# A change to a kernel

A Trainium2 kernel in Tile. Each change is traced through the code before it is run; then its result is given, and at the end why.

## The kernel

This version passes the check below.

~~~python
from contextlib import ExitStack
import concourse.bass as bass
import concourse.tile as tile
from concourse import mybir
from concourse.bass import ts
from concourse.masks import make_identity
from concourse._compat import with_exitstack
F32 = mybir.dt.float32
FR = mybir.dt.float32r
BF = mybir.dt.bfloat16
I32 = mybir.dt.int32
AF = mybir.ActivationFunctionType
ALU = mybir.AluOpType
AX = mybir.AxisListType
PSUM = bass.MemoryType.PSUM
TB = 384
@with_exitstack
def xattn_moe_kernel(
    ctx: ExitStack,
    tc: tile.TileContext,
    x: bass.AP,
    context: bass.AP,
    w_q: bass.AP,
    w_k: bass.AP,
    w_v: bass.AP,
    w_o: bass.AP,
    b_o: bass.AP,
    gate: bass.AP,
    W1: bass.AP,
    b1: bass.AP,
    W2: bass.AP,
    b2: bass.AP,
    out: bass.AP,
):
    nc = tc.nc
    P = 128
    B, S, D = x.shape
    C = context.shape[2]
    INNER = w_q.shape[1]
    DH = 64
    E, _, H = W1.shape
    G = 4
    NG = B // G
    T = G * S
    ND = D // P
    CB = C - P
    NI = INNER // P
    NH = H // P
    SCALE = DH ** -0.5
    EPS = 1e-5
    NTOK = B * S
    AHEAD = 4 * TB
    REG = NTOK - 2 * T + AHEAD
    NB = (2 * NTOK + E * (TB - 1)) // TB
    NBU = 2 * NTOK // TB + E // 2
    NBA = 7
    NT = TB // P
    assert NB % 2 == NBU % 2 and AHEAD >= 2 * T + TB
    RW = D + E + 1
    TOK = D + E
    keep = ctx.enter_context(tc.tile_pool(name="keep", bufs=1))
    slots = nc.dram_tensor("slots", (E * REG + TB, RW), F32, kind="Internal").ap()
    ident = keep.tile([P, P], F32, name="ident")
    make_identity(nc, ident)
    b1T = keep.tile([P, NH, E], F32, name="b1T")
    free = keep.tile([P, E], F32, name="free")
    for e in range(E):
        nc.gpsimd.memset(free[:, e : e + 1], float(e * REG))
    empty = keep.tile([P, NT, RW], F32, name="empty")
    nc.gpsimd.memset(empty, 0.0)
    def empties():
        emptyi = keep.tile([P, NT], I32, name="emptyi")
        nc.gpsimd.iota(emptyi, pattern=[[1, NT]], base=NTOK, channel_multiplier=NT)
        nc.vector.tensor_copy(empty[:, :, TOK], emptyi)
        nc.sync.dma_start(out=slots[E * REG :].rearrange("(p i) d -> p i d", i=NT), in_=empty)
        nc.sync.dma_start(out=out[NTOK:].rearrange("(p i) d -> p i d", i=NT), in_=empty[:, :, 0:D])
    small = ctx.enter_context(tc.tile_pool(name="small", bufs=2))
    rows = ctx.enter_context(tc.tile_pool(name="rows", bufs=1))
    order = keep.tile([P, G, E], F32, name="order")
    for e in range(E):
        nc.gpsimd.memset(order[:, :, e : e + 1], float(E - e))
    ones = keep.tile([P, P], BF, name="ones")
    nc.vector.memset(ones, 1.0)
    tri = keep.tile([P, P], BF, name="tri")
    nc.gpsimd.affine_select(
        out=tri, in_=ones, pattern=[[1, P]], compare_op=ALU.is_gt, fill=0.0, base=0, channel_multiplier=-1
    )
    toki = keep.tile([P, NG * G], I32, name="toki")
    nc.gpsimd.iota(toki, pattern=[[P, NG * G]], base=0, channel_multiplier=1)
    tok = keep.tile([P, NG * G], F32, name="tok")
    nc.vector.tensor_copy(tok, toki)
    half = keep.tile([P, G], F32, name="half")
    nc.gpsimd.memset(half, -0.5)
    wg = keep.tile([P, ND, E], F32, name="wg")
    def layernorm(xs, dst, name):
        mv = small.tile([P, G, 2], F32, tag="mv", name=f"mv_{name}")
        for t in range(G):
            st = small.tile([P, 6], F32, tag="st", name=f"st_{name}_{t}")
            nc.vector.bn_stats(st, xs[:, t, :])
            nc.vector.bn_aggr(mv[:, t, :], st)
        rs = small.tile([P, G], F32, tag="rs", name=f"rs_{name}")
        nc.vector.tensor_scalar(rs, mv[:, :, 1], EPS, None, ALU.add)
        nc.gpsimd.tensor_tensor(rs, rs, half, ALU.pow)
        for t in range(G):
            last = nc.vector.tensor_scalar(
                dst[:, t, 0:D], xs[:, t, :], mv[:, t, 0:1], rs[:, t : t + 1], ALU.subtract, ALU.mult
            )
        return last
    def flat(p):
        return p.rearrange("p t s -> p (t s)")
    scaled = []
    def best(g, n, score):
        m = small.tile([P, G], F32, tag="m", name=f"m{n}_{g}")
        nc.vector.tensor_reduce(m, score, AX.X, ALU.max)
        key = small.tile([P, G, E], F32, tag="key", name=f"key{n}_{g}")
        nc.vector.tensor_tensor(key, score, m.unsqueeze(2).to_broadcast([P, G, E]), ALU.is_equal)
        nc.vector.tensor_tensor(key, key, order, ALU.mult)
        km = small.tile([P, G], F32, tag="km", name=f"km{n}_{g}")
        nc.vector.tensor_reduce(km, key, AX.X, ALU.max)
        hot = small.tile([P, G, E], F32, tag=f"hot{n}", name=f"hot{n}_{g}")
        nc.vector.tensor_tensor(hot, key, km.unsqueeze(2).to_broadcast([P, G, E]), ALU.is_equal)
        return hot
    def dispatch(g, xs):
        row = rows.tile([P, G, RW], F32, tag="row", name=f"row_{g}")
        with tc.issue_after(layernorm(xs, row, f"f{g}").ins):
            nc.vector.tensor_copy(row[:, :, TOK], tok[:, ts(g, G)])
        nc.scalar.dma_start(
            out=out[g * T : (g + 1) * T].rearrange("(t p) d -> p t d", p=P), in_=xs
        )
        yield
        nT = rows.tile([P, ND, T], F32, tag="nT", name=f"nT_{g}")
        for c in range(ND):
            pt = ps_tr.tile([P, G, P], F32, tag="tr", name=f"np_{g}_{c}")
            for t in range(G):
                nc.tensor.transpose(pt[:, t, :], row[:, t, ts(c, P)], ident)
            (nc.scalar.copy if c == 0 else nc.vector.tensor_copy)(nT[:, c], flat(pt))
        yield
        pg = ps_mm.tile([P, G, E], F32, tag="mm", name=f"pg_{g}")
        for t in range(G):
            for c in range(ND):
                nc.tensor.matmul(
                    pg[:, t, :], nT[:, c, ts(t, P)], wg[:, c, :], start=(c == 0), stop=(c == ND - 1)
                )
        yield
        m = small.tile([P, G], F32, tag="gm", name=f"gm_{g}")
        nc.vector.tensor_reduce(m, pg, AX.X, ALU.max)
        raw = small.tile([P, G, E], F32, tag="praw", name=f"praw_{g}")
        nc.vector.tensor_tensor(raw, pg, m.unsqueeze(2).to_broadcast([P, G, E]), ALU.subtract)
        nc.scalar.activation(raw, raw, AF.Exp)
        s = small.tile([P, G], F32, tag="gs", name=f"gs_{g}")
        nc.vector.tensor_reduce(s, raw, AX.X, ALU.add)
        nc.vector.reciprocal(s, s)
        nc.vector.tensor_tensor(raw, raw, s.unsqueeze(2).to_broadcast([P, G, E]), ALU.mult)
        hot1 = best(g, 1, raw)
        rest = small.tile([P, G, E], F32, tag="rest", name=f"rest_{g}")
        nc.vector.scalar_tensor_tensor(rest, hot1, -2.0, raw, ALU.mult, ALU.add)
        hot2 = best(g, 2, rest)
        both = small.tile([P, G + 1, E], BF, tag="both", name=f"both_{g}")
        nc.gpsimd.memset(both[:, G], 0.0)
        nc.vector.tensor_tensor(both[:, 0:G], hot1, hot2, ALU.add)
        for _ in range(2 if g == NG - 1 else 1):
            yield
        pr = ps_mm.tile([P, G + 1, E], F32, tag="mm", name=f"pr_{g}")
        nc.tensor.matmul(pr, tri, both, start=True, stop=False)
        for t in range(1, G + 1):
            last = t == G
            nc.tensor.matmul(pr[:, t:, :], ones, both[:, : G + 1 - t, :], start=False, stop=last)
        slot = small.tile([P, G, E], F32, tag="slot", name=f"slot_{g}")
        nc.vector.tensor_tensor(
            slot, pr[:, 0:G, :], free.unsqueeze(1).to_broadcast([P, G, E]), ALU.add
        )
        nc.vector.tensor_tensor(free, pr[:, G, :], free, ALU.add)
        nc.vector.tensor_tensor(raw, raw, both[:, 0:G], ALU.mult)
        nc.vector.tensor_reduce(s, raw, AX.X, ALU.add)
        nc.vector.tensor_scalar(s, s, 1e-12, None, ALU.max)
        nc.vector.reciprocal(s, s)
        nc.vector.tensor_tensor(
            row[:, :, D : D + E], raw, s.unsqueeze(2).to_broadcast([P, G, E]), ALU.mult
        )
        yield
        sel = small.tile([P, 2, G], F32, tag="sel", name=f"sel_{g}")
        for n, hot in ((0, hot1), (1, hot2)):
            nc.vector.tensor_tensor(hot, hot, slot, ALU.mult)
            nc.vector.tensor_reduce(sel[:, n, :], hot, AX.X, ALU.add)
        idx = small.tile([P, 2, G], I32, tag="idx", name=f"idx_{g}")
        nc.vector.tensor_copy(idx, sel)
        for k in range(2 * G):
            if k in (2, 5) or g == NG - 1:
                yield
            t, n = divmod(k, 2)
            with tc.issue_after(scaled[-1]):
                d = nc.gpsimd.indirect_dma_start(
                    out=slots,
                    out_offset=bass.IndirectOffsetOnAxis(ap=idx[:, n, t : t + 1], axis=0),
                    in_=row[:, t, :],
                    in_offset=None,
                )
            tc.add_to_no_dep_group("dispatch", d.ins)
            tc.declare_no_dep(d.ins, group="dispatch", reason="each token and choice has its own slot")
            if g >= NG - 2:
                tc.add_to_no_dep_group("last", d.ins)
    ps_mm = ctx.enter_context(tc.tile_pool(name="ps_mm", bufs=4, space=PSUM))
    ps_tr = ctx.enter_context(tc.tile_pool(name="ps_tr", bufs=2, space=PSUM))
    NK = -(-NTOK // TB)
    def numbered(meta, pattern, base, name):
        i = meta.tile([P] + [n for _, n in pattern], I32, tag="numbers", name=f"{name}i")
        nc.gpsimd.iota(i, pattern=pattern, base=base, channel_multiplier=0)
        f = meta.tile([P] + [n for _, n in pattern], F32, name=name)
        nc.vector.tensor_copy(f, i)
        return f
    def schedule(meta, n, count, begin, name):
        cum = meta.tile([P, E + 1], F32, name=f"cum{name}")
        nc.vector.memset(cum[:, 0:1], 0.0)
        nc.vector.tensor_copy(cum[:, 1:], count)
        for e in range(1, E):
            nc.vector.tensor_tensor(cum[:, e + 1 : e + 2], cum[:, e + 1 : e + 2], cum[:, e : e + 1], ALU.add)
        blk = numbered(meta, [[1, n], [0, E + 1]], 0, f"blk{name}")
        ge = meta.tile([P, n, E + 1], F32, name=f"ge{name}")
        nc.vector.tensor_tensor(ge, blk, cum.unsqueeze(1).to_broadcast([P, n, E + 1]), ALU.is_ge)
        hot = meta.tile([P, n, E], F32, name=f"hot{name}")
        nc.vector.tensor_tensor(hot, ge[:, :, 0:E], ge[:, :, 1:], ALU.subtract)
        shift = meta.tile([P, E], F32, name=f"shift{name}")
        nc.vector.scalar_tensor_tensor(shift, cum[:, 0:E], -float(TB), begin, ALU.mult, ALU.add)
        first = meta.tile([P, n, E], F32, name=f"first{name}")
        nc.vector.scalar_tensor_tensor(
            first, blk[:, :, 0:E], float(TB), shift.unsqueeze(1).to_broadcast([P, n, E]), ALU.mult, ALU.add
        )
        nc.vector.tensor_tensor(first, first, hot, ALU.mult)
        nos = meta.tile([P, 2, n], F32, name=f"nos{name}")
        nc.vector.tensor_reduce(nos[:, 0, :], first, AX.X, ALU.add)
        nc.vector.scalar_tensor_tensor(
            nos[:, 0, :], ge[:, :, E], float(E * REG), nos[:, 0, :], ALU.mult, ALU.add
        )
        nc.vector.tensor_reduce(nos[:, 1, :], ge[:, :, 1:E], AX.X, ALU.add)
        nosi = meta.tile([P, 2, n], I32, name=f"nosi{name}")
        nc.vector.tensor_copy(nosi, nos)
        return hot, nosi
    def multiples(meta, base, op, name):
        lim = numbered(meta, [[REG, E], [TB, NK]], base, f"lim{name}")
        nc.vector.tensor_tensor(lim, lim, free.unsqueeze(2).to_broadcast([P, E, NK]), op)
        count = meta.tile([P, E], F32, name=f"count{name}")
        nc.vector.tensor_reduce(count, lim, AX.X, ALU.add)
        return count
    plan = {}
    def prefill():
        freei = keep.tile([P, E], I32, name="freei")
        nc.vector.tensor_copy(freei, free)
        for e in range(E):
            r = nc.sync.value_load(freei[0:1, e : e + 1], min_val=e * REG, max_val=e * REG + NTOK - 2 * T)
            d = nc.sync.dma_start(
                out=slots[bass.ds(r, AHEAD), :].rearrange("(n p i) d -> p n (i d)", i=NT, p=P),
                in_=empty.rearrange("p i d -> p (i d)").unsqueeze(1).to_broadcast([P, AHEAD // TB, NT * RW]),
            )
            tc.add_to_no_dep_group("fill", d.ins)
            tc.declare_no_dep(d.ins, group="fill", reason="each expert has its own region")
    def rest(meta):
        done = meta.tile([P, E], F32, name="done")
        nc.vector.tensor_reduce(done, plan["A"][0].rearrange("p n e -> p e n"), AX.X, ALU.add)
        count = multiples(meta, 0, ALU.is_lt, "B")
        total = meta.tile([P, 1], F32, name="total")
        nc.vector.tensor_reduce(total, count, AX.X, ALU.add)
        plan["used"] = meta.tile([P, 1], I32, name="used")
        nc.vector.tensor_copy(plan["used"], total)
        nc.vector.tensor_tensor(count, count, done, ALU.subtract)
        begin = meta.tile([P, E], F32, name="begin")
        nc.vector.scalar_tensor_tensor(begin, done, float(TB), plan["start"], ALU.mult, ALU.add)
        plan["B"] = schedule(meta, NB - NBA, count, begin, "B")
    def of(b, what):
        hot, nosi = plan["A" if b < NBA else "B"]
        return (hot if what == "hot" else nosi), (b if b < NBA else b - NBA)
    behind = []
    def numbers(b):
        nosi, k = of(b, "nosi")
        r = nc.sync.value_load(nosi[0:1, 0, k : k + 1], min_val=0, max_val=E * REG)
        e = nc.sync.value_load(nosi[0:1, 1, k : k + 1], min_val=0, max_val=E - 1)
        return r, e
    def fetch(b):
        with tc.issue_after(behind[-1]) if behind else ExitStack():
            r, e = numbers(b)
        w1 = wpool.tile([P, ND, H], F32, tag="w1", name=f"w1_{b}")
        nc.sync.dma_start(
            out=w1,
            in_=W1[bass.ds(e, 1)].rearrange("o (c p) h -> p (o c) h", p=P),
        )
        xb = bpool.tile([P, NT, RW], F32, tag="xb", name=f"xb_{b}")
        d = nc.sync.dma_start(out=xb, in_=slots[bass.ds(r, TB), :].rearrange("(p i) d -> p i d", i=NT))
        if b < NBA:
            tc.declare_no_dep(d.ins, group="last", reason="full blocks end before the last groups' slots")
        behind.append(d.ins)
        return xb, w1, e
    def fetch_second(b, e):
        w2 = wpool.tile([P, NH, D], F32, tag="w2", name=f"w2_{b}")
        nc.sync.dma_start(
            out=w2,
            in_=W2[bass.ds(e, 1)].rearrange("o (c p) d -> p (o c) d", p=P),
        )
        bb = wpool.tile([P, D], F32, tag="bb", name=f"bb_{b}", bufs=3)
        nc.sync.dma_start(out=bb, in_=b2[bass.ds(e, 1)].rearrange("o d -> (o d)").partition_broadcast(P))
        return w2, bb
    def split(hi, lo, src):
        nc.scalar.copy(hi, src)
        nc.vector.tensor_tensor(lo, src, hi.bitcast(F32), ALU.subtract)
    def prepare_first(b, xb, w1):
        x_hi = bpool.tile([P, ND, TB], FR, tag="x_hi", name=f"bx_hi_{b}")
        x_lo = bpool.tile([P, ND, TB], FR, tag="x_lo", name=f"bx_lo_{b}")
        w_hi = wpool.tile([P, ND, H], FR, tag="w1_hi", name=f"w1_hi_{b}")
        w_lo = wpool.tile([P, ND, H], FR, tag="w1_lo", name=f"w1_lo_{b}")
        bias = bpool.tile([P, NH], F32, tag="bias", name=f"bias_{b}")
        gt = bpool.tile([P, NT], F32, tag="gt", bufs=4, name=f"gt_{b}")
        tk = bpool.tile([P, NT], I32, tag="tk", bufs=4, name=f"tk_{b}")
        def parts():
            for c in range(ND):
                pt = ps_tr.tile([P, TB], F32, tag="tr", name=f"bxp_{b}_{c}")
                for t in range(NT):
                    nc.tensor.transpose(pt[:, ts(t, P)], xb[:, t, ts(c, P)], ident)
                split(x_hi[:, c], x_lo[:, c], pt)
                split(w_hi[:, c], w_lo[:, c], w1[:, c])
                if c == 0:
                    hot, k = of(b, "hot")
                    bs = bpool.tile([P, NH, E], F32, tag="bs", name=f"bs_{b}")
                    nc.vector.tensor_tensor(
                        bs, b1T, hot[:, k].unsqueeze(1).to_broadcast([P, NH, E]), ALU.mult
                    )
                    nc.vector.tensor_reduce(bias, bs, AX.X, ALU.add)
                if c == 1:
                    hot, k = of(b, "hot")
                    gs = bpool.tile([P, NT, E], F32, tag="gs", name=f"gs_{b}")
                    nc.vector.tensor_tensor(
                        gs, xb[:, :, D : D + E], hot[:, k].unsqueeze(1).to_broadcast([P, NT, E]), ALU.mult
                    )
                    nc.vector.tensor_reduce(gt, gs, AX.X, ALU.add)
                    nc.vector.tensor_copy(tk, xb[:, :, TOK])
                yield
        return (x_hi, x_lo, w_hi, w_lo, bias), (gt, tk), parts()
    def prepare_second(b, w2):
        w_hi = wpool.tile([P, NH, D], FR, tag="w2_hi", name=f"w2_hi_{b}")
        w_lo = wpool.tile([P, NH, D], FR, tag="w2_lo", name=f"w2_lo_{b}")
        def parts():
            for c in range(ND):
                half = ts(c, NH // ND)
                split(w_hi[:, half], w_lo[:, half], w2[:, half])
                yield
        return (w_hi, w_lo), parts()
    def first_layer(b, n, x_hi, x_lo, w_hi, w_lo, bias):
        ph = ps_mm.tile([P, TB], F32, tag="mm", name=f"ph_{b}_{n}")
        for c in range(ND):
            terms = [(w_hi, x_hi), (w_hi, x_lo), (w_lo, x_hi)]
            for k, (w, a) in enumerate(terms):
                nc.tensor.matmul(
                    ph, w[:, c, ts(n, P)], a[:, c], start=(c + k == 0), stop=(c == ND - 1 and k == 2)
                )
        h = hp.tile([P, TB], F32, tag="h", name=f"h_{b}_{n}")
        nc.scalar.activation(h, ph, AF.Relu, bias=bias[:, n : n + 1])
        h_hi = hp.tile([P, TB], FR, tag=f"h_hi{n}", name=f"h_hi_{b}_{n}")
        nc.scalar.activation(h_hi, ph, AF.Relu, bias=bias[:, n : n + 1])
        h_lo = hp.tile([P, TB], FR, tag=f"h_lo{n}", name=f"h_lo_{b}_{n}")
        nc.vector.tensor_tensor(h_lo, h, h_hi.bitcast(F32), ALU.subtract)
        return h_hi, h_lo
    def second_layer(b, t, hs, bb, w_hi, w_lo, gt, tk):
        y = bpool.tile([P, D], F32, tag="y", name=f"y_{b}_{t}", bufs=3)
        pool, tag = (ps_y, "y") if t < 2 else (ps_mm, "mm")
        py = pool.tile([P, D], F32, tag=tag, name=f"py_{b}_{t}")
        for n in range(NH):
            h_hi, h_lo = hs[n]
            terms = [(h_hi, w_hi), (h_hi, w_lo), (h_lo, w_hi)]
            for k, (a, w) in enumerate(terms):
                nc.tensor.matmul(
                    py, a[:, ts(t, P)], w[:, n], start=(n + k == 0), stop=(n == NH - 1 and k == 2)
                )
        nc.vector.tensor_tensor(y, py, bb, ALU.add)
        nc.gpsimd.tensor_tensor(y, y, gt[:, t : t + 1].to_broadcast([P, D]), ALU.mult)
        d = nc.gpsimd.indirect_dma_start(
            out=out,
            out_offset=bass.IndirectOffsetOnAxis(ap=tk[:, t : t + 1], axis=0),
            in_=y,
            in_offset=None,
            compute_op=ALU.add,
        )
        tc.add_to_no_dep_group(f"combine{b}", d.ins)
        tc.declare_no_dep(d.ins, group=f"combine{b}", reason="an expert has a token once")
    def experts(begin, end):
        behind.clear()
        got = {b: fetch(b) for b in range(begin, begin + 2)}
        w2, bb = fetch_second(begin, got[begin][2])
        first, gated, parts = prepare_first(begin, *got[begin][:2])
        yield
        for _ in parts:
            yield
        pend = None
        for b in range(begin, end):
            got.pop(b)
            if b + 2 < end:
                got[b + 2] = fetch(b + 2)
            second, parts2 = prepare_second(b, w2)
            if b + 1 < end:
                following, gated2, parts = prepare_first(b + 1, *got[b + 1][:2])
            hs = []
            for n in range(NH):
                hs.append(first_layer(b, n, *first))
                next(parts if n < ND else parts2, None)
                if pend is not None and n > 0:
                    second_layer(pend[0], n - 1, *pend[1:])
                yield
            pend = (b, hs, bb) + second + gated
            if b + 1 < end:
                w2, bb = fetch_second(b + 1, got[b + 1][2])
            first, gated = following, gated2
        for t in range(NT):
            second_layer(pend[0], t, *pend[1:])
    with ExitStack() as ctx1:
        const = ctx1.enter_context(tc.tile_pool(name="const", bufs=1))
        xpool = ctx1.enter_context(tc.tile_pool(name="xpool", bufs=2))
        one = ctx1.enter_context(tc.tile_pool(name="one", bufs=1))
        two = ctx1.enter_context(tc.tile_pool(name="two", bufs=2))
        early = ctx1.enter_context(ExitStack())
        inputs = early.enter_context(tc.tile_pool(name="inputs", bufs=1, side="right"))
        inputs2 = early.enter_context(tc.tile_pool(name="inputs2", bufs=2, side="right"))
        ps_sc = early.enter_context(tc.tile_pool(name="ps_sc", bufs=1, space=PSUM))
        def load_x(g):
            xs = xpool.tile([P, G, D], F32, tag="x", name=f"x_{g}")
            nc.sync.dma_start(out=xs, in_=x[g * G : (g + 1) * G].rearrange("b p d -> p b d"))
            return xs
        def load_context(g):
            cs = inputs.tile([P, G, 2 * P], F32, tag="ctx", name=f"ctx_{g}")
            src = context[g * G : (g + 1) * G].rearrange("b p d -> p b d")
            nc.sync.dma_start(out=cs[:, :, 0:C], in_=src)
            nc.sync.dma_start(out=cs[:, :, C : C + CB], in_=src[:, :, P:C])
            return cs
        def halves(dst_hi, dst_lo, src, scale=1.0):
            nc.scalar.mul(dst_hi, src, scale)
            nc.vector.scalar_tensor_tensor(dst_lo, src, scale, dst_hi.bitcast(F32), ALU.mult, ALU.subtract)
        def weights(n, parts, scale=1.0):
            hi = inputs.tile([P, 2, INNER], FR, name=f"w{n}_hi")
            lo = inputs.tile([P, 2, INNER], FR, name=f"w{n}_lo")
            def columns():
                for k in range(2):
                    cols = ts(k, INNER // 2)
                    raw = two.tile([P, 2, INNER // 2], F32, tag="at", bufs=3, name=f"w{n}_{k}")
                    for r, c, src in parts:
                        nc.sync.dma_start(out=raw[r, c], in_=src[:, cols])
                    yield
                    halves(hi[:, :, cols], lo[:, :, cols], raw, scale)
                    yield
            return (hi, lo), columns()
        def query_weights():
            return weights("q", [(slice(0, P), c, w_q[ts(c, P)]) for c in range(ND)], SCALE)
        def context_weights(n, w):
            lower, upper = slice(0, CB), slice(CB, P)
            return weights(n, [(slice(0, P), 0, w[0:P]), (lower, 1, w[P:C]), (upper, 1, w[P:C])])
        def output_weights():
            hi = const.tile([P, NI, D], FR, name="wo_hi")
            lo = const.tile([P, NI, D], FR, name="wo_lo")
            wov = w_o.rearrange("(c p) n -> p c n", p=P)
            for c in range(2):
                raw = two.tile([P, NI // 2, D], F32, tag="at", bufs=3, name=f"wo_{c}")
                nc.sync.dma_start(out=raw, in_=wov[:, ts(c, NI // 2)])
                halves(hi[:, ts(c, NI // 2)], lo[:, ts(c, NI // 2)], raw)
            return hi, lo
        def first_bias():
            b1r = const.tile([E * NH, P], F32, name="b1r")
            nc.sync.dma_start(out=b1r, in_=b1.rearrange("e (c p) -> (e c) p", p=P))
            b1p = ps_mm.tile([P, E, NH], F32, tag="mm", name="b1p")
            nc.tensor.transpose(b1p.rearrange("p e n -> p (e n)"), b1r, ident[: E * NH, : E * NH])
            nc.vector.tensor_copy(b1T, b1p.rearrange("p e n -> p n e"))
        keys = []
        for n in range(2):
            pair = []
            for s_ in ("hi", "lo"):
                k = inputs.tile([P, G, 2, S], FR, name=f"k_{s_}{n}")
                nc.gpsimd.memset(k.bitcast(F32), 0.0)
                pair.append(k)
            keys.append(pair)
        def context_side(g):
            cs = cin.pop(g)
            pt = ps_tr.tile([P, G, P], F32, tag="tr", name=f"cap_{g}")
            for t in range(G):
                nc.tensor.transpose(pt[:, t, :], cs[:, t, 0:P], ident)
            a_hi = inputs2.tile([P, T], FR, tag="ca_hi", name=f"ca_hi_{g}")
            nc.scalar.copy(a_hi, flat(pt))
            a_lo = inputs2.tile([P, T], FR, tag="ca_lo", name=f"ca_lo_{g}")
            nc.vector.tensor_tensor(a_lo, flat(pt), a_hi.bitcast(F32), ALU.subtract)
            pt = ps_tr.tile([P, G, P], F32, tag="tr", name=f"cbp_{g}")
            for t in range(G):
                nc.tensor.transpose(pt[:, t, :], cs[:, t, P : 2 * P], ident)
            b = inputs2.tile([P, T], FR, tag="cb", name=f"cb_{g}")
            nc.scalar.copy(b, flat(pt))
            nc.vector.tensor_tensor(b[CB:P], flat(pt)[CB:P], b.bitcast(F32)[CB:P], ALU.subtract)
            return a_hi, a_lo, b
        def normalised(g):
            xn = inputs.tile([P, G, D], F32, tag="xn", name=f"xn_{g}")
            layernorm(xin[g], xn, f"a{g}")
            return xn
        def add_bias(g):
            with tc.issue_after(scaled[-1]):
                nc.gpsimd.tensor_tensor(xin[g], xin[g], bo.unsqueeze(1).to_broadcast([P, G, D]), ALU.add)
        def query_side(g, xn):
            hi = inputs.tile([P, ND, T], FR, tag="x_hi", name=f"x_hi_{g}")
            lo = inputs.tile([P, ND, T], FR, tag="x_lo", name=f"x_lo_{g}")
            def parts():
                for c in range(ND):
                    pt = ps_tr.tile([P, G, P], F32, tag="tr", name=f"xp_{g}_{c}")
                    for t in range(G):
                        nc.tensor.transpose(pt[:, t, :], xn[:, t, ts(c, P)], ident)
                    nc.scalar.copy(hi[:, c], flat(pt))
                    nc.vector.tensor_tensor(lo[:, c], flat(pt), hi[:, c].bitcast(F32), ALU.subtract)
                    yield
            return (hi, lo), parts()
        def context_terms(c, w, cols_c, cols_w):
            a_hi, a_lo, b = c
            hi, lo = w
            return [
                (a_hi[:, cols_c], hi[:, 0, cols_w]),
                (a_lo[:, cols_c], hi[:, 0, cols_w]),
                (a_hi[:, cols_c], lo[:, 0, cols_w]),
                (b[:, cols_c], hi[:, 1, cols_w]),
                (b[0:CB, cols_c], lo[0:CB, 1, cols_w]),
            ]
        def values(g, n, t, c):
            u = n * G + t
            v = one.tile([P, 512], F32, tag=f"v{n}{t}", name=f"v_{g}_{n}_{t}")
            pv = ps_mm.tile([P, 512], F32, tag="mm", name=f"pv_{g}_{u}")
            terms = context_terms(c, wv, ts(t, P), ts(n, 512))
            for k, (a, w) in enumerate(terms):
                nc.tensor.matmul(pv, a, w, start=(k == 0), stop=(k == len(terms) - 1))
            if t % 2 == 0:
                nc.vector.tensor_copy(v, pv)
            else:
                nc.scalar.copy(v, pv)
            vs[n, t] = v
        def project_queries(g, i, xT):
            hi, lo = xT
            pq = ps_mm.tile([P, T], F32, tag="mm", name=f"pq_{g}_{i}")
            terms = []
            for k in range(ND):
                terms += [
                    (wq_hi[:, k, ts(i, P)], hi[:, k]),
                    (wq_hi[:, k, ts(i, P)], lo[:, k]),
                    (wq_lo[:, k, ts(i, P)], hi[:, k]),
                ]
            for k, (w, a) in enumerate(terms):
                nc.tensor.matmul(pq, w, a, start=(k == 0), stop=(k == len(terms) - 1))
            q_hi = inputs2.tile([P, T], FR, tag="q_hi", name=f"q_hi_{g}_{i}")
            nc.scalar.copy(q_hi, pq)
            q_lo = inputs2.tile([P, T], FR, tag="q_lo", name=f"q_lo_{g}_{i}")
            nc.vector.tensor_tensor(q_lo, pq, q_hi.bitcast(F32), ALU.subtract)
            return q_hi, q_lo
        def project_keys(g, i, c):
            pk = ps_mm.tile([P, T], F32, tag="mm", name=f"pk_{g}_{i}")
            terms = context_terms(c, wk, slice(0, T), ts(i, P))
            for k, (a, w) in enumerate(terms):
                nc.tensor.matmul(pk, w, a, start=(k == 0), stop=(k == len(terms) - 1))
            k_hi, k_lo = keys[i % 2]
            pkt = pk.rearrange("p (t k) -> p t k", k=S)
            for h in range(2):
                r = ts(h, DH)
                nc.scalar.copy(k_hi[r, :, h, :], pkt[r])
            for h in range(2):
                r = ts(h, DH)
                nc.vector.tensor_tensor(k_lo[r, :, h, :], pkt[r], k_hi.bitcast(F32)[r, :, h, :], ALU.subtract)
            return k_hi, k_lo
        def projections(g, i):
            return project_queries(g, i, xT[g]) + project_keys(g, i, cT[g])
        def scores(g, i, q_hi, q_lo, k_hi, k_lo):
            sc = ps_sc.tile([P, G, 2, S], F32, tag="sc", name=f"sc_{g}_{i}")
            for t in range(G):
                terms = [(q_hi, k_hi), (q_hi, k_lo), (q_lo, k_hi)]
                for n, (q, k) in enumerate(terms):
                    nc.tensor.matmul(
                        sc[:, t].rearrange("p h k -> p (h k)"),
                        q[:, ts(t, P)],
                        k[:, t].rearrange("p h k -> p (h k)"),
                        start=(n == 0),
                        stop=(n == 2),
                    )
            scf = sc.rearrange("p t h k -> p (t h) k")
            mx = small.tile([P, 2 * G], F32, tag="mx", name=f"mx_{g}_{i}")
            nc.vector.tensor_reduce(mx, scf, AX.X, ALU.max, negate=True)
            at = two.tile([P, 2 * G, S], F32, tag="at", bufs=3, name=f"at_{g}_{i}")
            for k in range(2 * G):
                nc.scalar.activation(at[:, k, :], scf[:, k, :], AF.Exp, bias=mx[:, k : k + 1])
            sm = small.tile([P, 2 * G], F32, tag="sm", name=f"sm_{g}_{i}")
            nc.vector.tensor_reduce(sm, at, AX.X, ALU.add)
            rc = small.tile([P, 2 * G], F32, tag="rc", name=f"rc_{g}_{i}")
            nc.vector.reciprocal(rc, sm)
            d = nc.gpsimd.tensor_tensor(at, at, rc.unsqueeze(2).to_broadcast([P, 2 * G, S]), ALU.mult)
            scaled.append(d.ins)
            return at
        def turn(g, i, at):
            aT = []
            for h in range(2):
                pt = ps_tr.tile([P, G, S], F32, tag="tr", name=f"atp_{g}_{i}_{h}")
                for t in range(G):
                    nc.tensor.transpose(pt[:, t, :], at[:, 2 * t + h, :], ident)
                a = two.tile([P, G, S], F32, tag="aT", name=f"aT_{g}_{i}_{h}")
                nc.scalar.copy(a, pt)
                aT.append(a)
            return aT
        def mix(g, i, aT):
            col = i * P % 512
            po = ps_mm.tile([P, T], F32, tag="mm", name=f"av_{g}_{i}")
            for t in range(G):
                for h in range(2):
                    nc.tensor.matmul(
                        po[ts(h, DH), ts(t, P)],
                        vs[i * P // 512, t][:, col + h * DH : col + (h + 1) * DH],
                        aT[h][:, t, :],
                        start=True,
                        stop=True,
                    )
            hi = one.tile([P, T], FR, tag=f"o_hi{i}", name=f"o_hi_{g}_{i}")
            nc.scalar.copy(hi, po)
            lo = one.tile([P, T], FR, tag=f"o_lo{i}", name=f"o_lo_{g}_{i}")
            nc.vector.tensor_tensor(lo, po, hi.bitcast(F32), ALU.subtract)
            return hi, lo
        outputs = {}
        def project(g, t, oT):
            po, first = outputs.pop((g, t), (None, 0))
            if po is None:
                po = ps_mm.tile([P, D], F32, tag="mm", name=f"po_{g}_{t}")
            for i in range(first, len(oT)):
                hi, lo = oT[i]
                terms = [(hi, wo_hi), (hi, wo_lo), (lo, wo_hi)]
                for k, (a, w) in enumerate(terms):
                    nc.tensor.matmul(
                        po, a[:, ts(t, P)], w[:, i], start=(i + k == 0), stop=(i == NI - 1 and k == 2)
                    )
            if len(oT) == NI:
                nc.vector.tensor_tensor(xin[g][:, t, :], po, xin[g][:, t, :], ALU.add)
            else:
                outputs[g, t] = po, len(oT)
        NJ = NG * NI
        cT, xT, vs, qk, at = {}, {}, {}, {}, {}
        wk, wk_parts = context_weights("k", w_k)
        wv, wv_parts = context_weights("v", w_v)
        (wq_hi, wq_lo), wq_parts = query_weights()
        with tc.manual_schedule():
            cin = {0: load_context(0)}
            next(wk_parts)
            next(wv_parts)
            xin = {0: load_x(0)}
            next(wq_parts)
            cT[0] = context_side(0)
            next(wk_parts)
            next(wv_parts)
            xn = normalised(0)
            ks = [project_keys(0, i, cT[0]) for i in range(2)]
            next(wq_parts)
            for t in range(G):
                values(0, 0, t, cT[0])
            xT[0], parts = query_side(0, xn)
            for _ in parts:
                pass
            for i in range(2):
                qk[i] = project_queries(0, i, xT[0]) + ks[i]
            bo = const.tile([P, D], F32, name="bo")
            nc.sync.dma_start(out=bo, in_=b_o.partition_broadcast(P))
        for parts in (wk_parts, wq_parts, wv_parts):
            for _ in parts:
                pass
        for i in range(2):
            at[i] = scores(0, i, *qk.pop(i))
        add_bias(0)
        qk[2] = projections(0, 2)
        wo_hi, wo_lo = output_weights()
        first_bias()
        nc.sync.dma_start(out=wg, in_=gate.rearrange("(c p) e -> p c e", p=P))
        empties()
        oT = []
        routing = None
        for j in range(NJ):
            g, i = divmod(j, NI)
            more = g + 1 < NG
            if j + 3 < NJ:
                g2, i2 = divmod(j + 3, NI)
                qk[j + 3] = projections(g2, i2)
            if not more and i == 6:
                project(g, 1, oT)
            aT = turn(g, i, at.pop(j))
            if not more and i >= 5:
                project(g, 0, oT)
            if j + 2 < NJ:
                at[j + 2] = scores(*divmod(j + 2, NI), *qk.pop(j + 2))
            if i == 4 and more:
                xT[g + 1], parts = query_side(g + 1, xn)
                next(parts)
            if i < G:
                values(g, 1, i, cT[g])
            elif more:
                values(g + 1, 0, i - G, cT[g + 1])
            if i == 1 and routing is not None:
                next(routing)
            oT.append(mix(g, i, aT))
            if i == 4 and more:
                next(parts)
            if more:
                if i == 0:
                    cin[g + 1] = load_context(g + 1)
                    xin[g + 1] = load_x(g + 1)
                elif i == 2:
                    cT[g + 1] = context_side(g + 1)
                elif i == 3:
                    add_bias(g + 1)
            if not more and i == 0:
                prefill()
                plan["start"] = numbered(keep, [[REG, E]], 0, "start")
                plan["A"] = schedule(keep, NBA, multiples(keep, TB, ALU.is_le, "A"), plan["start"], "A")
            if i != 1 and routing is not None:
                next(routing, None)
            if i == 1 and more:
                xn = normalised(g + 1)
            if i == NI - 1:
                for t in range(G):
                    project(g, t, oT)
                routing = dispatch(g, xin.pop(g))
                oT = []
            if not more and i == 5:
                early.close()
                wpool = ctx.enter_context(tc.tile_pool(name="wpool", bufs=2, side="right"))
                bpool = ctx.enter_context(tc.tile_pool(name="bpool", bufs=2, side="right"))
                hp = ctx.enter_context(tc.tile_pool(name="hp", bufs=2, side="right"))
                ps_y = ctx.enter_context(tc.tile_pool(name="ps_y", bufs=2, space=PSUM))
                work = experts(0, NBU)
                next(work)
            if not more and i > 5:
                next(work)
                next(work)
    meta = ctx.enter_context(tc.tile_pool(name="meta", bufs=1))
    for n, _ in enumerate(work):
        next(routing, None)
        if n == 6:
            rest(meta)
    used = nc.values_load(plan["used"][0:1, 0:1], min_val=0, max_val=NB)
    for b in range(NBU, NB, 2):
        with tc.If(used > b):
            for _ in experts(b, min(b + 2, NB)):
                pass
_INS = [
    "x", "ctx_768", "L0_xattn_w_q", "L0_xattn_w_k", "L0_xattn_w_v", "L0_xattn_w_o", "L0_xattn_b_o",
    "L0_ffn_gate", "L0_ffn_W1", "L0_ffn_b1", "L0_ffn_W2", "L0_ffn_b2",
]
def kernel(**inputs):
    import numpy as _np
    import concourse.bacc as _bacc
    import concourse.tile as _tile
    from concourse import mybir as _mybir
    from concourse.bass_utils import run_bass_kernel_spmd as _run
    nc = _bacc.Bacc("TRN2", target_bir_lowering=False, num_devices=1)
    arrays, args = {}, []
    for name in _INS:
        a = _np.ascontiguousarray(inputs[name])
        arrays[f"in_{name}_dram"] = a
        args.append(nc.dram_tensor(f"in_{name}_dram", a.shape, _mybir.dt.from_np(a.dtype), kind="ExternalInput").ap())
    b, s, d = inputs["x"].shape
    args.append(nc.dram_tensor("out_dram", (b * s + TB, d), _mybir.dt.float32, kind="ExternalOutput").ap())
    with _tile.TileContext(nc) as tc:
        xattn_moe_kernel(tc, *args)
    r = _run(nc, [arrays], core_ids=[0])
    return r.results[0]["out_dram"][: b * s].reshape(b, s, d)
~~~

## The check

Each version is built for the chip and then run in the instruction-level simulator with its race detector on. The run must end, and the outputs must be finite and agree with the reference within bounds. A version can fail by a data race, a semaphore race, a deadlock, NaN or inf, wrong values, a read of memory that it has not written, or a refusal by the build. The simulator fills memory that was never written with NaN and refuses most reads of bytes that still belong to an earlier tile. Tile gives a tile its slot at its first write; tiles of one tag take their slots in the order in which the code first writes them, while other ready work may be reordered; a deadlock over slots is found when the kernel is built. The race detector takes semaphore waits and drains, with what follows from them, as order. Queue order serves between TensorE's matmuls and transposes, except in the row-tile case below; on another engine it does not order a compute instruction's write after an earlier compute instruction's read, whatever the distance. It also counts as data races, when nothing orders them, two engines on one PSUM bank and 32-partition quadrant, reads included; two matmuls from different row tiles of one tiling mode into one bank and quadrant; and two Pool instructions in which different Q7 cores both read or both write the same 16 partitions, the cores being counted from each operand's start partition. A wait on an engine's compute instruction covers its earlier compute instructions. Most reads of SBUF or PSUM bytes last written under another tensor's name are refused, padding included.

## Change 1, to the kernel above

~~~diff
--- before.py
+++ after.py
@@ -85,13 +85,15 @@
     nc.gpsimd.affine_select(
         out=tri, in_=ones, pattern=[[1, P]], compare_op=ALU.is_gt, fill=0.0, base=0, channel_multiplier=-1
     )
-    toki = keep.tile([P, NG * G], I32, name="toki")
+    toki = rows.tile([P, NG * G], I32, tag="nT", name="toki")
     nc.gpsimd.iota(toki, pattern=[[P, NG * G]], base=0, channel_multiplier=1)
     tok = keep.tile([P, NG * G], F32, name="tok")
     nc.vector.tensor_copy(tok, toki)
     half = keep.tile([P, G], F32, name="half")
     nc.gpsimd.memset(half, -0.5)
-    wg = keep.tile([P, ND, E], F32, name="wg")
+    QP = P // 4
+    wg = keep.tile([P, ND, QP], F32, name="wg")
+    nc.gpsimd.memset(wg, 0.0)
     def layernorm(xs, dst, name):
         mv = small.tile([P, G, 2], F32, tag="mv", name=f"mv_{name}")
         for t in range(G):
@@ -135,17 +137,25 @@
                 nc.tensor.transpose(pt[:, t, :], row[:, t, ts(c, P)], ident)
             (nc.scalar.copy if c == 0 else nc.vector.tensor_copy)(nT[:, c], flat(pt))
         yield
-        pg = ps_mm.tile([P, G, E], F32, tag="mm", name=f"pg_{g}")
-        for t in range(G):
+        pl = ps_mm.tile([P, T // 2], F32, tag="mm", name=f"pl_{g}")
+        for h in range(2):
             for c in range(ND):
                 nc.tensor.matmul(
-                    pg[:, t, :], nT[:, c, ts(t, P)], wg[:, c, :], start=(c == 0), stop=(c == ND - 1)
+                    pl[ts(2 * h + c, QP)], wg[:, c], nT[:, c, ts(h, T // 2)], start=True, stop=True
                 )
+        lg = nT[:, 0, 0 : T // 2]
+        nc.scalar.copy(lg, pl)
         yield
+        pg = ps_mm.tile([P, G, ND, QP], F32, tag="mm", name=f"pg_{g}")
+        for t in range(G):
+            h, k = divmod(t, 2)
+            r = ts(h, P // 2)
+            nc.tensor.transpose(pg[:, t].rearrange("p c e -> p (c e)"), lg[r, ts(k, P)], ident[r, r])
+        raw = small.tile([P, G, E], F32, tag="praw", name=f"praw_{g}")
+        nc.vector.tensor_reduce(raw, pg[:, :, :, 0:E].rearrange("p t c e -> p t e c"), AX.X, ALU.add)
         m = small.tile([P, G], F32, tag="gm", name=f"gm_{g}")
-        nc.vector.tensor_reduce(m, pg, AX.X, ALU.max)
-        raw = small.tile([P, G, E], F32, tag="praw", name=f"praw_{g}")
-        nc.vector.tensor_tensor(raw, pg, m.unsqueeze(2).to_broadcast([P, G, E]), ALU.subtract)
+        nc.vector.tensor_reduce(m, raw, AX.X, ALU.max)
+        nc.vector.tensor_tensor(raw, raw, m.unsqueeze(2).to_broadcast([P, G, E]), ALU.subtract)
         nc.scalar.activation(raw, raw, AF.Exp)
         s = small.tile([P, G], F32, tag="gs", name=f"gs_{g}")
         nc.vector.tensor_reduce(s, raw, AX.X, ALU.add)
@@ -663,7 +673,7 @@
         qk[2] = projections(0, 2)
         wo_hi, wo_lo = output_weights()
         first_bias()
-        nc.sync.dma_start(out=wg, in_=gate.rearrange("(c p) e -> p c e", p=P))
+        nc.sync.dma_start(out=wg[:, :, 0:E], in_=gate.rearrange("(c p) e -> p c e", p=P))
         empties()
         oT = []
         routing = None
~~~

### Trace

1. The hunks in order.
   - `toki` moves from `keep` to `rows` under tag `"nT"`.
   - `wg` widens from `[P, ND, E]` to `[P, ND, QP]`, QP = 32, and a Pool memset zeroes it.
   - In `dispatch`, four matmuls write quadrants of `pl`, a `[P, T // 2]` tile of tag `mm`. ScalarE copies `pl` to `lg`, a view of `nT`.
   - After the yield, four transposes fill `pg`, `[P, G, ND, QP]`, also tag `mm`. A reduce over c writes `raw`, and the maximum and subtraction now read `raw`.
   - The gate DMA writes `wg[:, :, 0:E]`.

2. Shapes. `xn[:, t, ts(c, P)]` and `raw[r, c]` with `[P, 2, ...]` give ND = 2, so D = 256. S = 128, G = 4 and T = 512. `pl` holds 256 fp32 = 1024 bytes per partition. `pg` holds 4·2·32·4 = 1024 bytes. Each fits one 2 KiB bank.

3. `toki` in `rows`. Is the pool open by then? `rows = ctx.enter_context(...)` stands above `order`, so it is. The slot has one buffer. The iota writes it, `nc.vector.tensor_copy(tok, toki)` is its last reader, and `nT_0` is first written only in the first routing step. Its release needs nothing that comes after `nT_0`, so there is no slot cycle. `nT` is then written in full for c = 0 and c = 1 under its own name before any read, so no stale `toki` bytes are read.

4. `wg`. The memset covers all 64 elements per partition, and the DMA overwrites columns 0 to E−1 of each c. It is a write after a write on a tracked tile, so the DMA waits for Pool. Columns E to 31 stay 0.0, so no NaN enters the matmuls. The DMA's last dim is contiguous on both sides. Growth per partition is at most 256 bytes, with 64 bytes of `toki` gone from `keep`. The total cannot be formed from the printed lines, as the input shapes are only partly fixed.

5. The four matmuls into `pl`.
   - h=0, c=0: partitions 0–31, stationary `wg[:, 0]` `[128, 32]`, moving `nT[:, 0, 0:256]`.
   - h=0, c=1: partitions 32–63.
   - h=1, c=0: partitions 64–95.
   - h=1, c=1: partitions 96–127, moving `nT[:, 1, 256:512]`.

   Does one `start=True` clear another's bits? The Trainium skill's PSUM page makes the cleared region the bank times the quadrants written, and each matmul has its own quadrant, with nothing accumulated. All use K = 128 from partition 0, so the row tile is one and only the column tile differs. Different column tiles may share a bank. This place closes on `pl[ts(2 * h + c, QP)]`. All 128 partitions and 256 columns are written.

6. `nc.scalar.copy(lg, pl)` overwrites `nT[:, 0, 0:256]`, which matmul h=0, c=0 reads. The copy also reads quadrant 3 of `pl`, so it must wait on the last matmul, and that wait covers the earlier ones. The write after the read is ordered. ScalarE reading PSUM and writing SBUF in fp32 is legal. `lg` row 64h + 32c + e, column j holds the part-c logit of expert e for token 256h + j.

7. The transposes into `pg`, by hand:
   - t=0: h=0, k=0, r = 0:64, input `lg[0:64, 0:128]`, identity `ident[0:64, 0:64]`, output `pg[:, 0]` `[128, 64]`.
   - t=1: h=0, k=1, same rows, input columns 128:256.
   - t=2: h=1, k=0, r = 64:128, input `lg[64:128, 0:128]`, identity `ident[64:128, 64:128]`.
   - t=3: h=1, k=1, same rows as t=2.

   Values: token 128t is 256h + 128k, so the blocks match. The identity block is a true 64×64 identity in both cases, and its start partition equals the data's. Each output is 128 partitions by 64 columns.

8. Which part of the array does each use? The row tile follows the operands' start partition. t=0 and t=1 contract 64 rows from partition 0, while t=2 and t=3 contract 64 rows from partition 64. Both pairs have the same mode, 64 rows by 128 columns, but sit on different row tiles. Their outputs go to one `pg` tile, hence one bank, on all four quadrants. Are disjoint columns enough? No: the Trainium skill's PSUM page says different row tiles may not access one bank at the same time, and that software must synchronise them.

9. Is there a wait between t=1 and t=2? Both read `lg`, whose sole producer is the ScalarE copy, and both need only `ident`. t=2 depends on nothing that follows t=1's completion. No reader of `pg` stands between them; the first is `tensor_reduce(raw, ...)` after all four. Tile leaves these two TensorE instructions to queue order, and the check does not accept queue order across row tiles of one mode in one bank and quadrant. So t=1 (row 0) and t=2 (row 64) are unordered on one bank and quadrant, already at g = 0. Likewise t=0 against t=2 and t=3.

10. Could the passing code's 64-row matmuls suggest otherwise? `(b[0:CB, cols_c], lo[0:CB, 1, cols_w])` contracts partitions 0–63 only, and its neighbours in the same `pv` or `pk` group use all 128 rows, another mode. It never pairs row 0 with row 64 in one bank. `mix` uses K = 128 with two column tiles. Neither is the new case.

11. The remaining places. The reduce takes `[P, 4, E, 2]` from PSUM, one PSUM input, and writes fp32 to SBUF; its last axis is c, so it adds the two partial logits. The padding columns are not read. The in-place subtraction is legal. `pl` is freed by its copy before `pg` needs a slot, so the four `mm` slots see no cycle from this pair. The number of yields is unchanged. The split sum differs from the old accumulation only by rounding.

12. Weighing. Operands are legal, the bytes read are written, and the values come out right if the transposes land in turn. The one fault is certain in every group: two row tiles of one mode write one PSUM bank and its quadrants with only queue order between them. The space sum is a far smaller doubt. The forecast is a data race reported at the transposes into `pg`.

Verdict before the run: it fails with a data race (chance of passing: 5 in 100).

### Result

The version failed with a data race.

~~~text
PsumBankConflict: PSUM bank conflict (core 0): PE WRITE(pg_0_1686) and the earlier PE WRITE(pg_0_1686) both use PSUM bank 0, partitions 0-31, and nothing orders them: the earlier instruction is PE instruction #756 and engine PE is only synchronized with PE instructions through #733. PSUM collision: two Tensor Engine matmuls from different row tiles (stationary operands at SBUF partitions 0 and 64, tiling mode 64x128) write the same PSUM bank quadrant (partitions 0-127 and 0-127) without ordering. The PE array runs different row tiles of one tiling mode concurrently; on trn2 this is NRT error 1004 (PSUM_COLLISION) at 4 or more fp32 columns per matmul and silently wrong sums at 1-2 columns.
Prior Instruction I-1688 :  PE Matmult out=[dt.float32@pg_0_1686_set+64:[[256, 128], [1, 64]]] in=[dt.float32@ident_58_set:[[128, 64], [1, 64]], dt.float32@nT_0_1445_set+128:[[1024, 64], [1, 128]]] start_tensor_calc=True stop_tensor_calc=True is_transpose=True tile_size=(64, 128) tile_position=(0, 0) 
Current Instruction I-1689 :  PE Matmult out=[dt.float32@pg_0_1686_set+128:[[256, 128], [1, 64]]] in=[dt.float32@ident_58_set+8256:[[128, 64], [1, 64]], dt.float32@nT_0_1445_set+65536:[[1024, 64], [1, 128]]] start_tensor_calc=True stop_tensor_calc=True is_transpose=True tile_size=(64, 128) tile_position=(64, 0) 
~~~

## Trying a fix

Steps 8 and 9 found this fault. Instructions #756 and its successor, I-1688 and I-1689, are the transposes for t=1 and t=2 into `pg_0_1686`, at tile positions (0, 0) and (64, 0) in mode 64x128. Contracting all 128 rows leaves one row tile.

~~~diff
--- before.py
+++ after.py
@@ -147,11 +147,12 @@
         nc.scalar.copy(lg, pl)
         yield
-        pg = ps_mm.tile([P, G, ND, QP], F32, tag="mm", name=f"pg_{g}")
-        for t in range(G):
-            h, k = divmod(t, 2)
-            r = ts(h, P // 2)
-            nc.tensor.transpose(pg[:, t].rearrange("p c e -> p (c e)"), lg[r, ts(k, P)], ident[r, r])
+        pg = ps_mm.tile([P, 2, 2 * ND, QP], F32, tag="mm", name=f"pg_{g}")
+        for k in range(2):
+            nc.tensor.transpose(pg[:, k].rearrange("p c e -> p (c e)"), lg[:, ts(k, P)], ident)
         raw = small.tile([P, G, E], F32, tag="praw", name=f"praw_{g}")
-        nc.vector.tensor_reduce(raw, pg[:, :, :, 0:E].rearrange("p t c e -> p t e c"), AX.X, ALU.add)
+        for h in range(2):
+            nc.vector.tensor_reduce(
+                raw[:, ts(h, 2)], pg[:, :, ts(h, ND), 0:E].rearrange("p k c e -> p k e c"), AX.X, ALU.add
+            )
         m = small.tile([P, G], F32, tag="gm", name=f"gm_{g}")
         nc.vector.tensor_reduce(m, raw, AX.X, ALU.max)
~~~

Both transposes now contract 128 rows from partition 0, so no second row tile writes the bank. Column 64h + 32c + e of block k holds token 256h + 128k + p, and the reduce for h fills `raw` at t = 2h + k. `pg` stays at 1024 bytes in one bank, with no added tile. What remains is a fault hidden behind the first one, or a routing choice that turns on the rounding of the split sum; both seem small. Chance of passing: 88 in 100.

The patched version passed the check.

The run confirms that no unordered row-tile pair or other fault is left for the check; the patched version was not run on a chip. The patch cures the fault without added waits: two 128-row transposes replace four 64-row ones. Another place would be one PSUM tile for each value of `h`, at one more `mm` slot; that was not tested.

## Why change 1 failed

The rule is on the Trainium skill's PSUM page: different row tiles may not access one bank at the same time, and software must order them. Before the change, every matmul into `pg` contracted all 128 rows of `nT[:, c, ts(t, P)]`, so one row tile wrote the bank. A chip would meet the fault too: each failing transpose writes 64 fp32 columns, well inside the range of error 1004 (not run).

The trace in hindsight. Steps 8 and 9 decided it and hold: they gave the rule and the pair t=1 and t=2. Step 3 is wrong on one point: the first `next(routing)` runs `dispatch` only to its first `yield`, so `nT_0` is first written in the second routing step; its finding on the slot stands. Step 4's "64 bytes of `toki` gone" rests on an unprinted batch size: the code gives NG·G·4 bytes, and NG = B // 4 is not fixed by the printed lines. Recounts agree: `pl` 256·4 and `pg` 4·2·32·4 are 1024 bytes each, and the message's nT row of 1024 elements fits ND·T = 2·512. The build finished, which settles the space doubt of step 4. The four column-tile matmuls of step 5 drew no report, and the patched version passed with them unchanged.

To carry over. When TensorE matmuls or transposes contract fewer than 128 partitions, note each operand's start partition; if two row tiles of one mode write one PSUM bank and quadrant, look for a real wait between them, because disjoint columns and queue order do not suffice.
